# A change to a kernel

A Trainium2 kernel in Tile. Each change is traced through the code before it is run; then its result is given, and at the end why.

## The inputs

From the reference program:

~~~python
kernel_name = 'mk_conv_preact_d4_conv_nhwc128_e787d1'
~~~

The reference program's inputs, by name, type and shape:

~~~text
x: float32 [2, 128, 128, 128]
L0_conv_Wq: float32 [128, 128]
L0_conv_bq: float32 [128]
L0_conv_Wk: float32 [128, 128]
L0_conv_bk: float32 [128]
L0_conv_Wv: float32 [128, 128]
L0_conv_bv: float32 [128]
L0_conv_Wp: float32 [128, 128]
L0_conv_bp: float32 [128]
L0_conv_bias_table: float32 [2209, 4]
L1_conv_w1: float32 [128, 128, 16, 2]
L1_conv_w2: float32 [128, 128, 16, 2]
L1_conv_ff_w0: float32 [128, 512]
L1_conv_ff_b0: float32 [512]
L1_conv_ff_w1: float32 [512, 128]
L1_conv_ff_b1: float32 [128]
L1_conv_ln_g: float32 [128]
L1_conv_ln_b: float32 [128]
L2_conv_Wf: float32 [128, 128]
L2_conv_bf: float32 [128]
L2_conv_Wi: float32 [128, 128]
L2_conv_bi: float32 [128]
L2_conv_Wd: float32 [128, 128]
L2_conv_bd: float32 [128]
L2_conv_A_real: float32 [64, 7, 7]
L2_conv_A_imag: float32 [64, 7, 7]
L2_conv_B_real: float32 [64, 7, 7]
L2_conv_B_imag: float32 [64, 7, 7]
L3_conv_W_in: float32 [512, 128]
L3_conv_conv_w: float32 [256, 1, 3, 3]
L3_conv_conv_b: float32 [256]
L3_conv_x_proj_w: float32 [4, 40, 256]
L3_conv_dt_proj_w: float32 [4, 256, 8]
L3_conv_dt_proj_b: float32 [4, 256]
L3_conv_A_logs: float32 [1024, 16]
L3_conv_Ds: float32 [1024]
L3_conv_ln_w: float32 [256]
L3_conv_ln_b: float32 [256]
L3_conv_W_out: float32 [128, 256]
~~~

## The kernel

This version passes the check below. Parts that the changes do not touch are left out, as marked.

~~~python
import math
from contextlib import ExitStack, contextmanager
import numpy as np
import concourse.bass as bass
import concourse.tile as tile
from concourse import mybir
F32 = mybir.dt.float32
AF = mybir.ActivationFunctionType
ALU = mybir.AluOpType
PSUM = bass.MemoryType.PSUM
DRAM = bass.MemoryType.DRAM
P = 128
NB = 2
C = 128
HW = 128
# ... lines 16 to 20 left out
class Consts:
    def __init__(self, ctx, tc, ins):
        nc = tc.nc
        pool = ctx.enter_context(tc.tile_pool(name="consts", bufs=1))
        self.ident = pool.tile([P, P], F32, name="ident")
        nc.sync.dma_start(self.ident, ins["c_ident"])
# ... lines 27 to 32 left out
def rsqrt_of(nc, out, in_, eps, mhalf):
    nc.gpsimd.tensor_scalar(out, in_, eps, None, ALU.add)
    nc.gpsimd.tensor_tensor(out, out, mhalf, ALU.pow)
def group_affine(tc, cs, small, psum, stats, scale, shift, tag, ps_tag="gn_ps"):
# ... lines 37 to 44 left out
    nc.vector.tensor_tensor(dev, mv[:, 0:1], mean, ALU.subtract)
    var = small.tile([P, 1], F32, name=f"gn_var_{tag}", tag="gn_var")
    nc.vector.scalar_tensor_tensor(var, dev, dev, mv[:, 1:2], ALU.mult, ALU.add)
# ... lines 48 to 51 left out
    rsqrt_of(nc, scale, gvar, 1e-5, cs.mhalf[:, 0:1])
    nc.vector.tensor_scalar(shift, mean, scale, -1.0, ALU.mult, ALU.mult)
def halves_affine(tc, cs, small, psum, stats, scale, shift, tag):
# ... lines 55 to 59 left out
    nc.vector.tensor_tensor(low, cs.group[:, 0:half], cs.group[:, half:P], ALU.add)
# ... lines 61 to 65 left out
    def grouped(a, name):
        ps = psum.tile([P, 512], F32, name=f"hn_{name}_ps_{tag}", tag=f"hn_{name}_ps")
        nc.tensor.matmul(ps[:, 0:2], mat, a, start=True, stop=True)
        out = small.tile([P, 2], F32, name=f"hn_{name}_{tag}", tag=f"hn_{name}")
        nc.vector.tensor_copy(out, ps[:, 0:2])
# ... lines 71 to 78 left out
    nc.vector.tensor_tensor(dev, mv[:, :, 0], mean, ALU.subtract)
    nc.vector.tensor_tensor(dev, dev, dev, ALU.mult)
    nc.vector.tensor_tensor(dev, dev, mv[:, :, 1], ALU.add)
    var = merged(grouped(dev, "var"), "var")
    mean = merged(mean, "mean")
    rsqrt_of(nc, scale, var, 1e-5, cs.mhalf[:, 0:1])
    nc.vector.tensor_scalar(shift, mean, scale, -1.0, ALU.mult, ALU.mult)
@contextmanager
def in_order(tc):
# ... lines 88 to 94 left out
    last = {}
    for i in traced[start:]:
        prev = last.get(i.engine)
# ... lines 98 to 103 left out
        last[i.engine] = i
def layer0(tc, cs, ins, x, x1, stats1):
    nc = tc.nc
    NH, HD, WS, HS = 4, 32, 16, 8
# ... lines 108 to 110 left out
    with ExitStack() as ctx:
# ... lines 112 to 128 left out
        bias = w.tile([P, 2, NH, 1024], F32, name="relbias")
        tab = ins["table_rev"]
        for qt in range(2):
            for h in range(NH):
                for r in range(4):
# ... lines 134 to 140 left out
                    nc.scalar.dma_start(
                        bias[p0 : p0 + 32, qt, h, :].rearrange("p (a b) -> p a b", b=32), src
# ... lines 143 to 150 left out
        nc.vector.tensor_tensor(rowb, rowps[:, 0:P], bprow, ALU.add)
# ... lines 152 to 161 left out
        def stats_group(b, blk, g, ps, tag):
            xl = stats[b, blk]
            tps = ps.tile([P, 4, P], F32, name=f"xt_{b}_{blk}_{g}", tag=tag)
            for j in range(4):
                nc.tensor.transpose(tps[:, j, :], xl[:, 4 * g + j, :], cs.ident)
            nc.vector.bn_stats(stats[b][:, blk * 2 + g, :], tps.rearrange("p a b -> p (a b)"))
# ... lines 168 to 182 left out
        def strip_group(b, k, half, g, ps, tag):
            xl, flip = xs_[b, k, half]
            sc, sh = affine[b]
            tps = ps.tile([P, 4, P], F32, name=f"xq_{b}_{k}_{half}_{g}", tag=tag)
            for j in range(4):
                r = 4 * g + j
                nc.tensor.transpose(tps[:, j, :], xl[:, 7 - r if flip else r, :], cs.ident)
            r = 8 * half + 4 * g
            nc.vector.tensor_scalar(
                xs_[b, k][:, r : r + 4, HS : HS + HW], tps, sc, sh, ALU.mult, ALU.add
# ... lines 193 to 197 left out
        def keys(b, k, j):
# ... lines 199 to 206 left out
            nc.vector.tensor_scalar(
                kc[b, k].rearrange("p a b -> p (a b)")[:, cols], kps[:, 0:384],
                bcol["k"], None, ALU.add,
# ... lines 210 to 219 left out
        held = {}
        def residual(m):
# ... lines 222 to 229 left out
            nc.gpsimd.tensor_tensor(
                xres, xres, rowb.unsqueeze(1).to_broadcast([P, 2, C]), ALU.add
# ... lines 232 to 243 left out
        def queries(m):
# ... lines 245 to 255 left out
            nc.vector.tensor_scalar(
                turned(qT), qps[:, 0:256].rearrange("p (a q) -> p a q", q=P),
                bcol["q"], qscale, ALU.add, ALU.mult,
# ... lines 259 to 288 left out
        def biased(u, g, h):
# ... lines 290 to 297 left out
            nc.vector.tensor_tensor_reduce(
                v["s", qt][:, h, cols], v["sps", qt, g][h], bias[:, qt, h, cols],
                op0=ALU.add, op1=ALU.min, scale=-1.0, scalar=3.0e38,
                accum_out=v["nm", qt][:, g, h : h + 1],
            )
        def exponentials(u):
# ... lines 304 to 307 left out
            for h in range(NH):
                nc.scalar.activation(
                    s[:, h, :], s[:, h, :], AF.Exp, bias=nm[:, 2, h : h + 1], scale=-1.0,
                    accum_out=v["sums"][:, qt, h : h + 1],
                )
        def turn(u, c):
# ... lines 314 to 319 left out
            for j in range(4):
                k0 = (4 * g + j) * P
                nc.tensor.transpose(tps[:, j, :], v["s", qt][:, h, k0 : k0 + P], cs.ident)
# ... lines 323 to 351 left out
        def spread(m):
            v = held[m]
            rps = ps_m.tile([P, 512], F32, name=f"rps_{m}", tag="misc")
            for qt in range(2):
                nc.tensor.matmul(
                    rps[:, qt * P : (qt + 1) * P], v["recx"][:, qt, :], cs.ident,
# ... lines 358 to 370 left out
        def project(m):
# ... lines 372 to 381 left out
            nc.vector.tensor_tensor(
                xo, pps[:, 0:256].rearrange("p (a c) -> p a c", c=C), v["xres"], ALU.add
# ... lines 384 to 389 left out
        def measure(m):
            b, wh, ww = wins[m]
            v = held.pop(m)
            xps = ps_m.tile([P, 512], F32, name=f"xps_{m}", tag="misc")
            for qt in range(2):
                nc.tensor.transpose(xps[:, qt * P : (qt + 1) * P], v["xo"][:, qt, :], cs.ident)
            nc.vector.bn_stats(stats1[b][:, wh * NW + ww, :], xps[:, 0:256])
# ... lines 397 to 436 left out
        slots = 2 * len(wins)
        with in_order(tc):
# ... lines 439 to 450 left out
            for u in range(-1, slots + 3):
# ... lines 452 to 496 left out
                if second:
                    spread(m)
# ... lines 499 to 504 left out
                if first:
                    measure(m - 1)
                if live:
                    background(u)
def layer1(tc, cs, ins, x1, x2, stats1, stats2):
    nc = tc.nc
    NM, NCOMP, HID = 16, 32, 512
    with ExitStack() as ctx:
# ... lines 513 to 542 left out
        for b in range(NB):
            gts = []
            with tc.tile_pool(name=f"l1_x_{b}", bufs=3) as xpool, \
                 tc.tile_pool(name=f"l1_f_{b}", bufs=2) as fpool, \
                 tc.tile_pool(name=f"l1_psa_{b}", bufs=2, space=PSUM) as psa:
                for d in range(2):
                    f = fpool.tile([P, 48, HW], F32, name=f"f_{b}_{d}", tag="f")
                    for blk in range(8):
# ... lines 551 to 556 left out
                        for g in range(2):
# ... lines 558 to 562 left out
                            n1 = n0 + 8 * g
                            nc.scalar.activation(
                                f[:, :, n1 : n1 + 8].rearrange("c k n -> c n k"), fps,
                                AF.Copy, scale=sc[:, b : b + 1],
                            )
                    nc.vector.tensor_scalar(f[:, 0, :], f[:, 0, :], sh0[:, b : b + 1], None, ALU.add)
# ... lines 569 to 581 left out
                    for g in range(8):
                        tps = psa.tile([P, 4, P], F32, name=f"gtp_{b}_{d}_{g}", tag="gtps")
                        for j in range(4):
                            n0 = 4 * (4 * g + j)
                            nc.tensor.transpose(
                                tps[:, j, :], gm[:, n0 : n0 + 4, :].rearrange("o n k -> o (n k)"), cs.ident
# ... lines 588 to 593 left out
            with tc.tile_pool(name=f"l1_acc_{b}", bufs=1) as accp, \
# ... lines 595 to 598 left out
                for d in (1, 0):
                    for g in range(32):
# ... lines 601 to 608 left out
                        else:
                            part = acc[:, 4 * g : 4 * g + 4, :]
                            nc.vector.tensor_tensor(part, part, ips, ALU.add)
                for tb in range(32):
                    t = f"{b}_{tb}"
                    xr = mp.tile([P, 4, C], F32, name=f"xr1_{t}", tag="xr1")
                    nc.sync.dma_start(xr, x1[b, 4 * tb : 4 * tb + 4].rearrange("r w c -> w r c"))
                    h1 = mp.tile([P, 4, 512], F32, name=f"h1_{t}", tag="h1")
                    src = acc[:, 4 * tb : 4 * tb + 4, :].rearrange("o h w -> o (h w)")
                    for j in range(4):
                        hps = psb.tile([P, 512], F32, name=f"hps_{t}_{j}", tag="hps")
                        nc.tensor.matmul(hps, fw0[:, j * P : (j + 1) * P], src, start=True, stop=True)
                        nc.scalar.activation(h1[:, j, :], hps, AF.Relu, bias=fb0[:, j : j + 1])
# ... lines 622 to 630 left out
                    nc.vector.tensor_tensor(h2, ops, wide(rows["ff_b1"]), ALU.add)
                    st = mp.tile([P, 4, 6], F32, name=f"st1_{t}", tag="st1")
                    mv = mp.tile([P, 4, 2], F32, name=f"mv1_{t}", tag="mv1")
                    for r in range(4):
                        nc.vector.bn_stats(st[:, r, :], h2[:, r, :])
# ... lines 636 to 638 left out
                    for r in range(4):
                        nc.vector.tensor_scalar(
                            h2[:, r, :], h2[:, r, :], mv[:, r, 0:1], rstd[:, r : r + 1],
                            ALU.subtract, ALU.mult,
                        )
                    nc.gpsimd.tensor_tensor(xr, xr, wide(rows["ln_b"]), ALU.add)
                    nc.vector.tensor_tensor(h2, h2, wide(rows["ln_g"]), ALU.mult)
                    xo = mp.tile([P, 4, C], F32, name=f"xo1_{t}", tag="xo1")
                    nc.vector.tensor_tensor(xo, h2, xr, ALU.add)
                    xps = psc.tile([P, 4, P], F32, name=f"xps1_{t}", tag="xps1")
                    for r in range(4):
                        nc.tensor.transpose(xps[:, r, :], xo[:, r, :], cs.ident)
                    xps = xps.rearrange("p a b -> p (a b)")
                    nc.vector.bn_stats(stats2[b][:, tb, :], xps)
                    xT = mp.tile([P, 512], F32, name=f"xT1_{t}", tag="xT1")
                    nc.scalar.copy(xT, xps)
                    nc.sync.dma_start(x2[b, :, 512 * tb : 512 * tb + 512], xT)
def layer2(tc, cs, ins, x2, x3, stats2, stats3):
    nc = tc.nc
    HC = C // 2
    N = 512
    STEPS = HW * HW // (2 * N)
    with ExitStack() as ctx:
# ... lines 662 to 674 left out
        one_col = w.tile([P, 1], F32, name="one_col")
        nc.gpsimd.memset(one_col, 1.0)
        eps_col = w.tile([P, 1], F32, name="eps_col")
        nc.gpsimd.memset(eps_col, 1e-8)
        minus = w.tile([P, P], F32, name="minus")
        nc.vector.tensor_scalar(minus, cs.ident, -1.0, None, ALU.mult)
# ... lines 681 to 692 left out
        bias = w.tile([P, NB, 3, 2], F32, name="bias")
        with tc.tile_pool(name="l2_gn_ps", bufs=1, space=PSUM) as gps:
            for b in range(NB):
# ... lines 696 to 699 left out
                for r in range(2):
                    cols = slice(r * HC, (r + 1) * HC)
                    for p0 in (0, HC):
                        nc.tensor.matmul(
                            aps[p0 : p0 + HC, r, :], cs.ident[:, cols], st, start=True, stop=True
# ... lines 705 to 708 left out
                                start=True, stop=True,
                            )
                nc.vector.tensor_copy(aff[:, :, b, :], aps)
                nc.vector.tensor_tensor(bias[:, b], bcol, bps, ALU.add)
                nc.vector.tensor_scalar(bias[:, b, 0], bias[:, b, 0], 2.0, None, ALU.add)
                nc.vector.tensor_scalar(wg[:, b], wcat, st[:, 0:1], None, ALU.mult)
        ps_g = pool("l2_ps_g", 2, space=PSUM)
        ps_a = pool("l2_ps_a", 1, space=PSUM)
        ps_s = pool("l2_ps_s", 1, space=PSUM)
        halves = ((0, 0), (HC, 1))
        held = {}
        V, A = nc.vector, nc.scalar
        def over(a, n=NB):
            return a.unsqueeze(1).to_broadcast([P, n, N])
        def pairs(a):
            return a.unsqueeze(1).to_broadcast([P, 2, NB, N])
        def both(a):
            return a.unsqueeze(1).unsqueeze(1).to_broadcast([P, 2, NB, N])
        def tile_of(i, name, shape, pl=one, tag=None):
            held.setdefault(i, {})[name] = t = pl.tile(shape, F32, name=f"{name}_{i}", tag=tag or f"l2{name}")
            return t
        D, W, H = [P, 2, NB, N], [P, NB, N], [P, N]
        def load(i):
            xT = tile_of(i, "xT", [P, NB, 2 * N], two)
            p0 = 2 * N * i
            for b in range(NB):
                nc.sync.dma_start(xT[:, b, :], x2[b, :, p0 : p0 + 2 * N])
            tab = tile_of(i, "tab", [P, 2 * N])
            nc.sync.dma_start(tab, ins["c_fft"][:, p0 : p0 + 2 * N])
        def load_halves(i):
            xh = tile_of(i, "xh", D, two)
            for q, h in halves:
                p0 = 2 * N * i + N * h
                for r in range(2):
                    nc.sync.dma_start(
                        xh[q : q + HC, r],
# ... lines 745 to 751 stand in the diff
                    nc.sync.dma_start(
                        x3[:, r * HC : (r + 1) * HC, p0 : p0 + N].rearrange("b c n -> c b n"),
                        xh[q : q + HC, r],
                    )
        def kernels(i, j, name):
            ps = tile_of(i, name, [P, 2, N], ps_a, "l2aps")
            for r in range(2):
                for q, h in halves:
                    nc.tensor.matmul(
                        ps[q : q + HC, r, :], ker[:, j, r, :], held[i]["tab"][:, h * N : (h + 1) * N],
                        start=True, stop=True,
                    )
            return ps
        def gate(i, j, r):
            ps = tile_of(i, f"g{j}{r}", W, ps_g, "l2gps")
            for b in range(NB):
                for q, h in halves:
                    nc.tensor.matmul(
                        ps[q : q + HC, b, :], wg[:, b, j, r * HC : (r + 1) * HC],
                        held[i]["xT"][:, b, h * N : (h + 1) * N], start=True, stop=True,
                    )
        def gated(i, j, r, out, func):
            for b in range(NB):
                A.activation(out[:, r, b], held[i][f"g{j}{r}"][:, b], func, bias=bias[:, b, j, r : r + 1])
        def front(i):
            h = lambda n: held[i][n]
            def a1():
                ps = kernels(i, 0, "aps")
                A.activation(tile_of(i, "sq", [P, 2, N]), ps, AF.Square)
            def a2():
                V.tensor_tensor(tile_of(i, "mag", H), h("sq")[:, 0], h("sq")[:, 1], ALU.add)
            def a3():
                A.activation(h("mag"), h("mag"), AF.Sqrt, bias=eps_col)
            def a4():
                V.tensor_scalar(tile_of(i, "rec", H), h("mag"), 1e-8, None, ALU.add)
            def a5():
                V.reciprocal(h("rec"), h("rec"))
            def a6():
                A.activation(h("mag"), h("mag"), AF.Sigmoid)
            def a7():
                V.scalar_tensor_tensor(h("rec"), h("mag"), 0.95, h("rec"), ALU.mult, ALU.mult)
            def a8():
                V.tensor_tensor(tile_of(i, "ar", [P, 2, N], two), h("aps"), over(h("rec"), 2), ALU.mult)
            def a9():
                A.activation(tile_of(i, "sq", [P, 2, N]), h("ar"), AF.Square)
            def a10():
                V.tensor_tensor(tile_of(i, "al", H, two), h("sq")[:, 0], h("sq")[:, 1], ALU.add)
                kernels(i, 1, "bps")
            def a11():
                A.copy(tile_of(i, "br", [P, 2, N]), h("bps"))
            def f1(r):
                if r == 0:
                    tile_of(i, "f", D, two)
                gated(i, 0, r, h("f"), AF.Sigmoid)
            def i1(r):
                if r == 0:
                    tile_of(i, "ig", D)
                gated(i, 1, r, h("ig"), AF.Sigmoid)
            def d1(r):
                if r == 0:
                    tile_of(i, "e", D)
                gated(i, 2, r, h("e"), AF.Abs)
            def d2(r):
# ... lines 815 to 839 stand in the diff
                        scale=aff[:, r, b, 0:1], bias=aff[:, r, b, 1:2],
                    )
            def v1():
                V.tensor_tensor(tile_of(i, "v", D, two), h("xn"), both(h("br")[:, 0]), ALU.mult)
            def v2():
                V.tensor_tensor(h("xn"), h("xn"), both(h("br")[:, 1]), ALU.mult)
            def v3():
                V.tensor_tensor(h("v")[:, 0], h("v")[:, 0], h("xn")[:, 1], ALU.subtract)
            def v4():
                V.tensor_tensor(h("v")[:, 1], h("v")[:, 1], h("xn")[:, 0], ALU.add)
            def v5():
                V.tensor_tensor(h("v"), h("v"), h("ig"), ALU.mult)
# ... lines 852 to 861 stand in the diff
            f, x = v["f"], v["v"]
            ar, ai = v["ar"][:, 0], v["ar"][:, 1]
# ... lines 864 to 872 stand in the diff
            def last(r):
# ... lines 874 to 906 stand in the diff
                lambda: tt(q, q, d, M),
# ... lines 908 to 917 stand in the diff
            load_halves(0)
            for i in range(-1, STEPS):
                if i + 2 < STEPS and i >= 0:
                    load(i + 2)
                elif i < 0:
                    load(1)
                    load_halves(1)
                ahead = front(i + 1) if i + 1 < STEPS else []
                behind = back(i) if i >= 0 else []
                n = max(len(behind), 1)
                for j in range(n):
                    if behind:
# ... lines 930 to 939 stand in the diff
    VEC = (3, 4, 5, 6, 7, 8)
    with ExitStack() as ctx:
        pool = lambda name, bufs, **kw: ctx.enter_context(tc.tile_pool(name=name, bufs=bufs, **kw))
        w = pool("l3a_w", 1)
        two = pool("l3a_two", 2)
        three = pool("l3a_three", 3)
        ps_t = pool("l3a_ps_t", 2, space=PSUM)
        ps_z = pool("l3a_ps_z", 2, space=PSUM)
        ps_c = pool("l3a_ps_c", 2, space=PSUM)
        win = w.tile([P, 256], F32, name="win")
        nc.sync.dma_start(win, ins["winT"][:, 0:256])
        cw = w.tile([P, len(MAT), 256], F32, name="cw")
        nc.sync.dma_start(cw.rearrange("p t e -> p (t e)"), rows_of(ins["conv_w_t"], len(MAT) * 256))
        cv = w.tile([P, 9, 2], F32, name="cv")
        nc.sync.dma_start(cv.rearrange("p t e -> p (t e)"), cols_of(ins["conv_w_t"], 9 * 256))
        cb = w.tile([P, 2], F32, name="cb")
        nc.sync.dma_start(cb, cols_of(ins["L3_conv_conv_b"], 256))
        nc.vector.tensor_tensor(
            cw, cw, win.unsqueeze(1).to_broadcast([P, len(MAT), 256]), ALU.mult
        )
        for b in range(NB):
            for hg in range(4):
                xpad = two.tile([P, 34, 130], F32, name=f"xpad_{b}_{hg}", tag="xpad")
                nc.gpsimd.memset(xpad[:, :, 0:1], 0.0)
                nc.gpsimd.memset(xpad[:, :, 129:130], 0.0)
                if hg == 0:
                    nc.gpsimd.memset(xpad[:, 0:1, 1:129], 0.0)
                if hg == 3:
                    nc.gpsimd.memset(xpad[:, 33:34, 1:129], 0.0)
                r = max(32 * hg - 1, 0)
                end = min(32 * hg + 33, HW)
                while r < end:
                    n = min(8, end - r)
                    xl = two.tile([P, 8, HW], F32, name=f"x3l_{b}_{hg}_{r}", tag="x3l")
                    nc.sync.dma_start(
                        xl[:, 0:n, :].rearrange("c r w -> c (r w)"), x3[b, :, r * HW : (r + n) * HW]
                    )
                    p0 = r - 32 * hg + 1
                    nc.scalar.activation(
                        xpad[:, p0 : p0 + n, 1:129], xl[:, 0:n, :], AF.Identity,
                        bias=sh[:, b : b + 1], scale=sc[:, b : b + 1],
# ... lines 981 to 983 left out
                for e in range(2):
# ... lines 985 to 999 left out
                    for g in range(4):
# ... lines 1001 to 1011 left out
                        for i, tap in enumerate(VEC):
                            dy, dx = tap // 3, tap % 3
                            r = 8 * g + dy
                            nc.vector.scalar_tensor_tensor(
                                acc, xz[:, r : r + 8, dx : dx + HW], cv[:, tap, e : e + 1],
                                cps if i == 0 else acc, ALU.mult, ALU.add,
                            )
                        nc.scalar.activation(
                            xwe[:, :, 8 * g : 8 * g + 8, :].rearrange("p g r w -> p r g w"),
                            acc.rearrange("p r (g w) -> p r g w", w=32),
                            AF.Silu, bias=cb[:, e : e + 1],
                        )
                for wg in range(4):
                    t = f"{b}_{hg}_{wg}"
                    xv = two.tile([P, 2, 32, 32], F32, name=f"xv_{t}", tag="xv")
                    for e in range(2):
                        nc.gpsimd.tensor_copy(xv[:, e], xw[e][:, wg].rearrange("p h w -> p w h"))
                        nc.sync.dma_start(
                            xs[0, b, hg, wg, :, e, :], xw[e][:, wg].rearrange("p h w -> p (h w)")
                        )
                        nc.sync.dma_start(
                            xs[1, b, hg, wg, :, e, :], xv[:, e].rearrange("p w h -> p (w h)")
                        )
                    xt = two.tile([P, 8, 256], F32, name=f"xt_{t}", tag="xt")
                    for g in range(4):
                        tps = ps_t.tile([P, 2, 2, P], F32, name=f"xtps_{t}_{g}", tag="x3t")
                        for j in range(2):
                            for e in range(2):
                                h0 = 4 * (2 * g + j)
                                nc.tensor.transpose(
                                    tps[:, j, e, :],
                                    xw[e][:, wg, h0 : h0 + 4, :].rearrange("p h w -> p (h w)"),
                                    cs.ident,
# ... lines 1045 to 1049 left out
def layer3_scan(tc, cs, ins, xs, xst, ys):
    nc = tc.nc
    NS, DR, NX, T = 16, 8, 40, 512
    with ExitStack() as ctx:
# ... lines 1054 to 1064 left out
        tc.keep_in_program_order(
            nc.scalar.preload_act_table_set("natural_log_exp_and_others")
# ... lines 1067 to 1082 left out
        nc.vector.tensor_tensor(dsk[:, 0], dsk[:, 0], dsk[:, 1], ALU.add)
        na = w.tile([P, 4, 32], F32, name="na")
        nc.sync.dma_start(na, ins["A_logs_t"])
        nc.scalar.activation(na, na, AF.Exp)
# ... lines 1087 to 1096 left out
        held = {}
# ... lines 1098 to 1102 left out
        def load_x(i):
# ... lines 1104 to 1106 left out
            nc.sync.dma_start(xc, xs[k % 2, b, hg, wg, :, :, sub * T : sub * T + T])
# ... lines 1108 to 1125 left out
            def f(i):
                k = parts[i][1]
                v = held[i]
                if e == 0:
                    v["xps"] = ps_m.tile([P, T], F32, name=f"xdps_{tag_of(i)}", tag="misc")
                nc.tensor.matmul(
                    v["xps"][0:NX, :], xpw[:, k, e, :], v["xc"][:, e, :],
                    start=(e == 0), stop=(e == 1),
                )
# ... lines 1135 to 1140 left out
            nc.sync.dma_start(v["cd"], xd[DR + NS : NX, :])
            v["xd"] = xd
        def turn_b(i):
            v = held[i]
            v["bps"] = ps_m.tile([P, 4, NX], F32, name=f"btps_{tag_of(i)}", tag="misc")
            for j in range(4):
                nc.tensor.transpose(
                    v["bps"][:, j, :], v["xd"][0:NX, j * P : (j + 1) * P], cs.ident[0:NX, 0:NX]
                )
        def turned_b(i):
            v = held[i]
            v["bt"] = two.tile([P, 4, NX], F32, name=f"bt_{tag_of(i)}", tag="bt")
            nc.vector.tensor_copy(v["bt"], v["bps"])
        def ranks(e):
            def f(i):
                k = parts[i][1]
                v = held[i]
                ps = ps_m.tile([P, T], F32, name=f"dtps_{tag_of(i)}_{e}", tag="misc")
                nc.tensor.matmul(
                    ps, dtw[:, k, e * P : (e + 1) * P], v["xd"], start=True, stop=True
                )
                v.setdefault("dps", []).append(ps)
            return f
        def softplus_a(i):
            v = held[i]
            ae = one.tile([P, 2, T], F32, name=f"ae_{tag_of(i)}", tag="ae")
            for e in range(2):
                nc.scalar.activation(ae[:, e, :], v["dps"][e], AF.Abs)
            nc.scalar.activation(ae, ae, AF.Exp, scale=-1.0)
            v["ae"] = ae
        def softplus_b(i):
            v = held[i]
            up = one.tile([P, 2, T], F32, name=f"up_{tag_of(i)}", tag="up")
            nc.vector.tensor_scalar(up, v["ae"], 1.0, None, ALU.add)
            v["up"] = up
        def softplus_c(i):
            v = held[i]
# ... lines 1178 to 1197 stand in the diff
            for n in range(4):
                src = bass.AP(dd.tensor, dd.offset, [[T, 32], [32 * T, 8], [1, T]])
                nc.sync.dma_start(db[32 * n : 32 * n + 32], src)
            cb = two.tile([P, 4, T], F32, name=f"cb_{t}", tag="cb")
            cd = v["cd"]
            for n in range(4):
                src = bass.AP(cd.tensor, cd.offset + n * T, [[0, 32], [4 * T, 4], [1, T]])
                nc.sync.dma_start(cb[32 * n : 32 * n + 32], src)
            v["db"], v["cb"] = db, cb
        def turn(g):
            def f(i):
                v = held[i]
                tps = ps_m.tile([P, 2, 2, P], F32, name=f"dltps_{tag_of(i)}_{g}", tag="misc")
                for j in range(2):
                    for e in range(2):
                        p0 = (2 * g + j) * P
                        nc.tensor.transpose(tps[:, j, e, :], v["dl"][:, e, p0 : p0 + P], cs.ident)
                v.setdefault("tps", []).append(tps)
            return f
        def turned(g):
            def f(i):
                v = held[i]
                if g == 0:
                    v["du"] = two.tile([P, 4, 256], F32, name=f"du_{tag_of(i)}", tag="du")
                nc.vector.tensor_tensor(
                    v["du"][:, 2 * g : 2 * g + 2, :], v["ut"][:, 2 * g : 2 * g + 2, :],
                    v["tps"][g].rearrange("p j e d -> p j (e d)"), ALU.mult,
                )
            return f
        def skip(e):
            def f(i):
                k = parts[i][1]
                v = held[i]
                if e == 0:
                    v["ysb"] = one.tile([P, 2, T], F32, name=f"ysb_{tag_of(i)}", tag="ysb")
                ysb, yps = v["ysb"], v["yps"]
                if k < 2:
                    nc.vector.scalar_tensor_tensor(
                        ysb[:, e, :], v["xc"][:, e, :], dsk[:, 0, k, e : e + 1], yps[e],
                        ALU.mult, ALU.add,
                    )
                else:
                    nc.vector.tensor_copy(ysb[:, e, :], yps[e])
            return f
        def unturn(g):
            def f(i):
                v = held[i]
                tps = ps_m.tile([P, 2, 2, P], F32, name=f"ytps_{tag_of(i)}_{g}", tag="misc")
                for j in range(2):
                    for e in range(2):
                        p0 = (2 * g + j) * P
                        nc.tensor.transpose(tps[:, j, e, :], v["ysb"][:, e, p0 : p0 + P], cs.ident)
                v.setdefault("ytps", []).append(tps)
            return f
        def store(i):
            b, k, s, sub = parts[i]
            v = held.pop(i)
            yt = one.tile([P, 4, 256], F32, name=f"yt_{tag_of(i)}", tag="yt")
            for g in range(2):
                nc.scalar.copy(
                    yt[:, 2 * g : 2 * g + 2, :], v["ytps"][g].rearrange("p j e d -> p j (e d)")
                )
            i0 = 8 * s + 4 * sub
            if k % 2 == 0:
                dst = ys[b, k].rearrange("(i j) d -> j i d", j=P)[:, i0 : i0 + 4, :]
            else:
                dst = ys[b, k].rearrange("(j i) d -> j i d", i=P)[:, i0 : i0 + 4, :]
            nc.sync.dma_start(dst, yt)
        steps = [
            (-15, "end", load_x), (-10, "end", load_u),
# ... lines 1268 to 1275 stand in the diff
        ]
        def at(g, place):
            for r, where, step in steps:
                i, rest = divmod(g - r, 8)
                if where == place and rest == 0 and 0 <= i < len(parts):
                    step(i)
        def exponentials(g):
            i, s = divmod(g, 8)
            q, e = divmod(s, 2)
            k = parts[i][1]
            da = three.tile([P, 4, T], F32, name=f"da_{tag_of(i)}_{s}", tag="da")
            for j in range(4):
                c = 8 * q + 4 * e + j
                nc.scalar.activation(
                    da[:, j, :], held[i]["db"][:, 4 * e + j, :], AF.Exp, scale=na[:, k, c : c + 1]
                )
            held[i][("da", s)] = da
        def products(g):
            i, s = divmod(g, 8)
            q, half = divmod(s, 2)
            v = held[i]
            but = five.tile([P, 2, 8, 4, 32], F32, name=f"but_{tag_of(i)}_{s}", tag="but")
            v[("but", q, half)] = but
            bt = v["bt"]
            du = v["du"].rearrange("p t (g c) -> p t g c", c=32)
            for j in range(2):
# ... lines 1302 to 1308 stand in the diff
                        )
                    else:
                        nc.scalar.activation(
                            but[:, j, :, n, :], du[:, tb], AF.Copy, scale=bt[:, tb, c : c + 1]
                        )
        def sums(g):
            i, s = divmod(g, 8)
            q, e = divmod(s, 2)
            v = held[i]
            if q == 0:
                v.setdefault("yps", {})[e] = ps_y.tile(
                    [P, T], F32, name=f"yps_{tag_of(i)}_{e}", tag=f"yps{e}"
                )
            hs = v.pop(("hs", s))
            for j in range(4):
                nc.tensor.matmul(
                    v["yps"][e][32 * j : 32 * j + 32, :], sel, hs[:, j, :],
                    start=(q == 0), stop=(q == 3),
                )
        def tiles(g):
            i, s = divmod(g, 8)
            q, e = divmod(s, 2)
            b, k, _, _ = parts[i]
            rev = k >= 2
            v = held[i]
            if (b, k) not in states:
                states[(b, k)] = two.tile([P, 32], F32, name=f"state_{b}_{k}", tag="state")
                nc.gpsimd.memset(states[(b, k)], 0.0)
            state = states[(b, k)]
            da = v.pop(("da", s))
            hs = three.tile([P, 4, T], F32, name=f"hs_{tag_of(i)}_{s}", tag="hs")
            c0 = 8 * q + 4 * e
            for j in range(4):
                ups = ps_u.tile([P, T], F32, name=f"ups_{tag_of(i)}_{s}_{j}", tag="ups")
                for tb in range(4):
                    nc.tensor.transpose(
                        ups[:, tb * P : (tb + 1) * P],
                        v[("but", q, tb // 2)][:, tb % 2, 4 * e + j].rearrange("p n c -> p (n c)"),
                        cs.ident,
# ... lines 1348 to 1351 left out
                nc.vector.tensor_tensor_scan(
                    o, a, u, state[:, c0 + j : c0 + j + 1], ALU.mult, ALU.add
# ... lines 1354 to 1356 left out
        def kept(g):
# ... lines 1358 to 1360 left out
            last = hs[:, :, 0:1] if k >= 2 else hs[:, :, T - 1 : T]
            nc.scalar.copy(states[(b, k)][:, 4 * s : 4 * s + 4].unsqueeze(2), last)
# ... lines 1363 to 1369 left out
        slots = 8 * len(parts)
        with in_order(tc):
            for g in range(-15, slots + 7):
# ... lines 1373 to 1377 left out
                at(g, "mid")
# ... lines 1379 to 1389 left out
                at(g, "end")
def layer3_out(tc, cs, ins, x3, ys, out, sc, sh):
    nc = tc.nc
    D = 256
    with ExitStack() as ctx:
# ... lines 1395 to 1397 left out
        ps = pool("l3c_ps", 2, space=PSUM)
        wz = w.tile([P, D], F32, name="wz")
# ... lines 1400 to 1402 left out
        lnw = w.tile([P, D], F32, name="lnw")
        nc.sync.dma_start(lnw, rows_of(ins["L3_conv_ln_w"], D))
        lnb = w.tile([P, D], F32, name="lnb")
        nc.sync.dma_start(lnb, rows_of(ins["L3_conv_ln_b"], D))
        wide = lambda a: a.unsqueeze(1).to_broadcast([P, 4, D])
        for b in range(NB):
            for it in range(32):
# ... lines 1410 to 1413 left out
                yl = two.tile([P, 4, 4, D], F32, name=f"yl_{t}", tag="yl")
# ... lines 1415 to 1419 left out
                nc.scalar.activation(
                    xT, xl, AF.Identity, bias=sh[:, b : b + 1], scale=sc[:, b : b + 1]
                )
                z = two.tile([P, 4, D], F32, name=f"z_{t}", tag="z")
                for g in range(2):
                    zps = ps.tile([P, 2, D], F32, name=f"zps_{t}_{g}", tag="zps")
# ... lines 1426 to 1428 left out
                y = two.tile([P, 4, D], F32, name=f"y_{t}", tag="y")
                nc.gpsimd.tensor_tensor(yl[:, 0], yl[:, 0], yl[:, 2], ALU.add)
                nc.vector.tensor_tensor(y, yl[:, 1], yl[:, 3], ALU.add)
                nc.vector.tensor_tensor(y, y, yl[:, 0], ALU.add)
                st = two.tile([P, 4, 6], F32, name=f"st3_{t}", tag="st3")
                mv = two.tile([P, 4, 2], F32, name=f"mv3_{t}", tag="mv3")
                for r in range(4):
                    nc.vector.bn_stats(st[:, r, :], y[:, r, :])
# ... lines 1437 to 1439 left out
                for r in range(4):
                    nc.vector.tensor_scalar(
                        y[:, r, :], y[:, r, :], mv[:, r, 0:1], rstd[:, r : r + 1],
                        ALU.subtract, ALU.mult,
                    )
                nc.vector.tensor_tensor(y, y, wide(lnw), ALU.mult)
                nc.gpsimd.tensor_tensor(y, y, wide(lnb), ALU.add)
                nc.vector.tensor_tensor(y, y, z, ALU.mult)
                yT = two.tile([P, 4, 2, P], F32, name=f"yT_{t}", tag="yT")
                for g in range(2):
                    yps = ps.tile([P, 2, 2, P], F32, name=f"yTp_{t}_{g}", tag="yTp")
                    for j in range(2):
                        for e in range(2):
                            nc.tensor.transpose(
                                yps[:, j, e, :], y[:, 2 * g + j, e * P : (e + 1) * P], cs.ident
                            )
                    nc.scalar.copy(yT[:, 2 * g : 2 * g + 2], yps)
                ops = ps.tile([P, 4, C], F32, name=f"ops3_{t}", tag="ops3")
                for r in range(4):
                    nc.tensor.matmul(ops[:, r, :], xl[:, r, :], cs.ident, start=True, stop=False)
# ... lines 1460 to 1466 left out
def program(tc, ins, out):
    nc = tc.nc
    with ExitStack() as ctx:
        dram = ctx.enter_context(tc.tile_pool(name="scratch", bufs=1, space=DRAM))
        cs = Consts(ctx, tc, ins)
# ... lines 1472 to 1475 left out
        xs = dram.tile([2, NB, 4, 4, P, 2, 1024], F32, name="xs")
# ... lines 1477 to 1490 left out
        layer3_conv(tc, cs, ins, x3, xs, xst, sc, sh)
        layer3_scan(tc, cs, ins, xs, xst, ys)
# ... lines 1493 to 1563 left out
~~~

## The check

Each version is built for the chip and then run in the instruction-level simulator with its race detector on. The run must end, and the outputs must be finite and agree with the reference within bounds. A version can fail by a data race, a semaphore race, a deadlock, NaN or inf, wrong values, a read of memory that it has not written, or a refusal by the build. The simulator fills memory that was never written with NaN and refuses most reads of bytes that still belong to an earlier tile. Tile gives a tile its slot at its first write; tiles of one tag take their slots in the order in which the code first writes them, while other ready work may be reordered; a deadlock over slots is found when the kernel is built.

## Change 1, to the kernel above

~~~diff
--- before.py
+++ after.py
@@ -745,7 +745,7 @@
                         x2[:, r * HC : (r + 1) * HC, p0 : p0 + N].rearrange("b c n -> c b n"),
                     )
         def store(i):
-            xh = held.pop(i)["xh"]
+            xh = held[i]["xh"]
             for q, h in halves:
                 p0 = 2 * N * i + N * h
                 for r in range(2):
@@ -815,25 +815,31 @@
                 if r == 0:
                     tile_of(i, "s", D)
                 gated(i, 2, r, h("s"), AF.Relu)
-            def d3():
-                nc.scalar.preload_act_table_set("natural_log_exp_and_others")
-                A.activation(h("e"), h("e"), AF.Exp, scale=-1.0)
-            def d4():
-                A.activation(tile_of(i, "up", D), h("e"), AF.Identity, bias=one_col)
-            def d5():
-                A.activation(tile_of(i, "ln", D), h("up"), AF.Ln)
-                V.scalar_tensor_tensor(h("up"), h("up"), -1.0, h("e"), ALU.add, ALU.subtract)
+            def d3(r):
+                if r == 0:
+                    nc.scalar.preload_act_table_set("natural_log_exp_and_others")
+                A.activation(h("e")[:, r], h("e")[:, r], AF.Exp, scale=-1.0)
+            def d4(r):
+                if r == 0:
+                    tile_of(i, "up", D)
+                A.activation(h("up")[:, r], h("e")[:, r], AF.Identity, bias=one_col)
+            def d5(r):
+                if r == 0:
+                    tile_of(i, "ln", D)
+                A.activation(h("ln")[:, r], h("up")[:, r], AF.Ln)
+            def c5():
+                V.scalar_tensor_tensor(h("e"), h("up"), -1.0, h("e"), ALU.add, ALU.subtract)
             def d6(r):
                 ps = tile_of(i, f"sp{r}", W, ps_s, "l2sps")
                 for b in range(NB):
                     nc.tensor.matmul(ps[:, b], cs.ident, h("s")[:, r, b], start=True, stop=False)
                     nc.tensor.matmul(ps[:, b], cs.ident, h("ln")[:, r, b], start=False, stop=False)
-                    nc.tensor.matmul(ps[:, b], minus, h("up")[:, r, b], start=False, stop=True)
+                    nc.tensor.matmul(ps[:, b], minus, h("e")[:, r, b], start=False, stop=True)
             def d7(r):
                 V.scalar_tensor_tensor(h("ig")[:, r], h(f"sp{r}"), 0.1, h("ig")[:, r], ALU.mult, ALU.mult)
             def n1(r):
                 if r == 0:
-                    tile_of(i, "xn", D, tag="l2e")
+                    tile_of(i, "xn", D, tag="l2up")
                 for b in range(NB):
                     A.activation(
                         h("xn")[:, r, b], h("xh")[:, r, b], AF.Identity,
@@ -852,10 +858,10 @@
             g = lambda j, r: (lambda: gate(i, j, r))
             k = lambda f, r: (lambda: f(r))
             return [
-                a1, g(0, 0), a2, g(0, 1), a3, a4, a5, a6, k(f1, 0), k(f1, 1), g(1, 0), a7, a8,
-                g(1, 1), a9, k(i1, 0), a10, k(i1, 1), g(2, 0), a11, g(2, 1), k(d1, 0), k(d2, 0),
-                k(d1, 1), k(d2, 1), d3, d4, d5, k(d6, 0), k(n1, 0), k(d7, 0), k(d6, 1), k(n1, 1),
-                k(d7, 1), v1, v2, v3, v4, v5,
+                g(2, 0), k(d1, 0), k(d2, 0), g(2, 1), k(d1, 1), k(d2, 1), a1, k(d3, 0), k(d3, 1),
+                a2, k(d4, 0), k(d4, 1), k(d5, 0), k(d5, 1), g(0, 0), a3, a4, g(0, 1), c5, a5, a6,
+                k(d6, 0), k(f1, 0), g(1, 0), k(f1, 1), g(1, 1), a7, k(i1, 0), a8, k(i1, 1), a9,
+                k(n1, 0), k(d7, 0), k(d6, 1), a10, k(n1, 1), a11, k(d7, 1), v1, v2, v3, v4, v5,
             ]
         def back(i):
             v = held[i]
@@ -864,9 +870,6 @@
             t, d, u, t2, S, p, q, b = (
                 tile_of(i, n, W) for n in ("t", "d", "u", "t2", "S", "p", "q", "b")
             )
-            m1 = tile_of(i, "m1", D)
-            m2 = tile_of(i, "m2", D, tag="l2s")
-            hv = tile_of(i, "hv", D, tag="l2ln")
             tt, stt = V.tensor_tensor, V.scalar_tensor_tensor
             sq = lambda o, a: A.activation(o, a, AF.Square)
             M, AD, SU = ALU.mult, ALU.add, ALU.subtract
@@ -874,33 +877,44 @@
                 ps = tile_of(i, f"xs{r}", W, ps_s, "l2sps")
                 for n in range(NB):
                     nc.tensor.matmul(ps[:, n], cs.ident, v["xh"][:, r, n], start=True, stop=False)
-                    nc.tensor.matmul(ps[:, n], cs.ident, hv[:, r, n], start=False, stop=False)
-                    nc.tensor.matmul(ps[:, n], cs.ident, m1[:, r, n], start=False, stop=True)
+                    nc.tensor.matmul(ps[:, n], cs.ident, v["hv"][:, r, n], start=False, stop=False)
+                    nc.tensor.matmul(ps[:, n], cs.ident, v["m1"][:, r, n], start=False, stop=True)
                 A.copy(v["xh"][:, r], ps)
+            def measure(r):
                 for n in range(NB):
-                    V.bn_stats(stats3[n][:, r * STEPS + i, :], ps[:, n])
+                    V.bn_stats(stats3[n][:, r * STEPS + i, :], v[f"xs{r}"][:, n])
+                if r == 1:
+                    store(i)
+                    if i + 2 < STEPS:
+                        load_halves(i + 2)
+            v["end"] = [lambda: last(0), lambda: measure(0), lambda: last(1), lambda: measure(1)]
+            end = held[i - 1]["end"] if i else 4 * [lambda: None]
             return [
+                end[0],
                 lambda: tt(t, f[:, 0], f[:, 1], AD),
                 lambda: (tt(t, t, over(ar), M), sq(u, t)),
                 lambda: tt(d, f[:, 0], f[:, 1], M),
                 lambda: (tt(d, d, over(v["al"]), M), sq(q, d)),
-                lambda: tt(m1, x, both(ar), M),
+                end[1],
+                end[2],
                 lambda: tt(u, u, d, SU),
                 lambda: (tt(t2, u, d, SU), sq(S, t2)),
-                lambda: tt(m2, x, both(ai), M),
                 lambda: tt(p, t, t2, M),
+                lambda: stt(b, t, 1.0, u, AD, AD),
                 lambda: stt(S, q, -2.0, S, M, AD),
                 lambda: (tt(S, p, S, M), sq(q, p)),
-                lambda: stt(b, t, 1.0, u, AD, AD),
                 lambda: (tt(u, d, u, M), sq(t2, u)),
-                lambda: tt(m1[:, 0], m1[:, 0], m2[:, 1], SU),
-                lambda: tt(m1[:, 1], m1[:, 1], m2[:, 0], AD),
+                end[3],
+                lambda: tt(tile_of(i, "m1", D), x, both(ar), M),
+                lambda: tt(tile_of(i, "m2", D, tag="l2up"), x, both(ai), M),
                 lambda: tt(p, p, u, SU),
                 lambda: stt(p, p, 1.0, b, AD, M),
                 lambda: tt(b, p, q, AD),
                 lambda: tt(q, q, d, M),
                 lambda: (tt(u, q, t2, SU), sq(q, S), sq(t2, u)),
-                lambda: tt(m1, m1, f, M),
+                lambda: tt(v["m1"][:, 0], v["m1"][:, 0], v["m2"][:, 1], SU),
+                lambda: tt(v["m1"][:, 1], v["m1"][:, 1], v["m2"][:, 0], AD),
+                lambda: tt(v["m1"], v["m1"], f, M),
                 lambda: tt(S, S, u, SU),
                 lambda: stt(S, S, 1.0, b, AD, M),
                 lambda: tt(b, S, q, AD),
@@ -908,10 +922,8 @@
                 lambda: tt(q, q, t2, SU),
                 lambda: tt(t, d, b, M),
                 lambda: stt(q, q, 1.0, t, AD, SU),
-                lambda: tt(hv, x, pairs(q), M),
-                lambda: tt(m1, m1, pairs(b), M),
-                lambda: last(0),
-                lambda: last(1),
+                lambda: tt(tile_of(i, "hv", D, tag="l2ln"), x, pairs(q), M),
+                lambda: tt(v["m1"], v["m1"], pairs(b), M),
             ]
         with in_order(tc):
             load(0)
@@ -930,10 +942,8 @@
                         behind[j]()
                     for step in ahead[len(ahead) * j // n : len(ahead) * (j + 1) // n]:
                         step()
-                if i >= 0:
-                    store(i)
-                    if i + 2 < STEPS:
-                        load_halves(i + 2)
+            for step in held[STEPS - 1]["end"]:
+                step()
 def layer3_conv(tc, cs, ins, x3, xs, xst, sc, sh):
     nc = tc.nc
     MAT = (0, 1, 2)
@@ -1178,20 +1188,29 @@
             dl = one.tile([P, 2, T], F32, name=f"dl_{tag_of(i)}", tag="dl")
             nc.scalar.activation(dl, v["up"], AF.Ln)
             v["dl"] = dl
-        def softplus_d(i):
-            v = held[i]
-            nc.vector.scalar_tensor_tensor(v["ae"], v["up"], -1.0, v["ae"], ALU.add, ALU.subtract)
+        def softplus_d(e):
+            def f(i):
+                v = held[i]
+                ps = v["dps"][e]
+                nc.vector.scalar_tensor_tensor(ps, ps, 0.0, v["ae"][:, e, :], ALU.max, ALU.add)
+            return f
         def softplus_e(e):
             def f(i):
-                dl, dps = held[i]["dl"], held[i]["dps"]
+                v = held[i]
+                ps = v["dps"][e]
                 nc.vector.scalar_tensor_tensor(
-                    dl[:, e, :], dps[e], 0.0, dl[:, e, :], ALU.max, ALU.add
-                )
+                    ps, v["up"][:, e, :], -1.0, ps, ALU.add, ALU.subtract
+                )
+            return f
+        def softplus_f(e):
+            def f(i):
+                v = held[i]
+                dl = v["dl"][:, e, :]
+                nc.vector.tensor_tensor(dl, dl, v["dps"][e], ALU.subtract)
             return f
         def spread(i):
             v = held[i]
             t = tag_of(i)
-            nc.vector.tensor_tensor(v["dl"], v["dl"], v["ae"], ALU.subtract)
             dd = dr.tile([2, P, T], F32, name=f"dd_{t}", tag="dd")
             nc.sync.dma_start(dd.rearrange("e p t -> p e t"), v["dl"])
             db = two.tile([P, 8, T], F32, name=f"db_{t}", tag="db")
@@ -1268,8 +1287,9 @@
             (-10, 1, project(0)), (-10, 2, project(1)), (-9, "head", projected),
             (-8, 0, turn_b), (-8, 1, ranks(0)), (-8, 2, ranks(1)),
             (-7, "head", softplus_a), (-7, 0, turned_b), (-7, 2, softplus_b),
-            (-6, "mid", softplus_c), (-6, 0, softplus_d),
-            (-5, 0, softplus_e(0)), (-5, 1, softplus_e(1)), (-5, 2, spread),
+            (-6, "mid", softplus_c), (-6, 0, softplus_d(0)), (-6, 1, softplus_d(1)),
+            (-6, 2, softplus_e(0)), (-6, 3, softplus_e(1)),
+            (-5, 0, softplus_f(0)), (-5, 1, softplus_f(1)), (-5, 2, spread),
             (-4, 0, turn(0)), (-4, 1, turn(1)), (-3, 0, turned(0)), (-3, 1, turned(1)),
             (9, 3, skip(0)), (10, 3, skip(1)), (13, 2, unturn(0)), (13, 3, unturn(1)),
             (14, "head", store),
@@ -1302,7 +1322,7 @@
                 tb = 2 * half + j
                 for n in range(4):
                     c = DR + 4 * q + n
-                    if n == 3:
+                    if n == 3 and (tb < 3 or q % 2):
                         nc.gpsimd.tensor_tensor(
                             but[:, j, :, n, :], du[:, tb],
                             bt[:, tb, c : c + 1].unsqueeze(2).to_broadcast([P, 8, 32]), ALU.mult,
~~~

### Trace

1. Hunks in order.
 - `store`: `held.pop(i)` becomes `held[i]`.
 - `d3`, `d4`, `d5` go per half; new `c5` writes `e` on VectorE instead of `up`; `d6` reads `e`; `xn` moves from tag `l2e` to `l2up`.
 - The `front` list is reordered (PSUM tags `l2gps`, `l2aps`, `l2sps`).
 - `back`: `m1`, `m2`, `hv` are created late; `m2` moves from `l2s` to `l2up`; `last` is split into `last` and `measure`; the end of step i runs inside step i+1, with `store` and `load_halves`.
 - The loop tail becomes a drain of `held[STEPS - 1]["end"]`.
 - Scan: `softplus_d/e/f` use `dps` in PSUM as scratch; the step table changes; `products` moves some n = 3 work from GpSimd to ScalarE.

2. Interleaving. The new `front` list has 9 + 12 + 10 + 12 = 43 entries: g20 0, d1/d2 at 1, 2, 4, 5, g21 3, a1 6, d3 7-8, a2 9, d4 10-11, d5 12-13, g00 14, a3 15, a4 16, g01 17, c5 18, a5 19, a6 20, d6(0) 21, f1 22 and 24, g10 23, g11 25, a7 26, i1 27 and 29, a8 28, a9 30, n1(0) 31, d7(0) 32, d6(1) 33, a10 34, n1(1) 35, a11 36, d7(1) 37, v1-v5 38-42. The `back` list has 34: end 0, 5, 6, 14; `m1` 15, `m2` 16, readers of `m2` 22-23, f product 24, `hv` 32, last `m1` product 33. Slot j runs back[j], then front[43j//34 : 43(j+1)//34]. So d4(0) falls at j=8, d5(0) at j=10, c5 at j=15, d6(0) at j=17, n1(0) at j=25, d7(0) and d6(1) at j=26, a10 at j=27, v4 at j=33.

3. Tag `l2up`, taken as one buffer. Does an owner still have a use after the next owner's first write? `up(i+1)` is written j=8-9, read by Ln at j=10-11 and by c5 at j=15; `m2(i)` is written j=16 and last read at j=23; `xn(i+1)` is written j=25 and last read by v4 at j=33; `up(i+2)` comes at j=8 of the next trip. In trip -1 only `up(0)`, then `xn(0)` occur. The three lifetimes are disjoint.

4. Tag `l2ln`: `ln(i+1)` runs from j=10 to d6(1) at j=26; `hv(i)` is written j=32 and read by `last(0)` at j=0 and `last(1)` at j=6 of the next trip, before `ln(i+2)` at j=10. `m1(i)` is read until that j=6 and `m1(i+1)` is written at j=15. `e` runs from j=1 to j=26, `s` from j=2 to j=26, with no other tenant now. All fit with one buffer.

5. PSUM. `l2sps`, one buffer: `xs0(i-1)` j=0, read by the copy and `measure(0)` at j=5; `xs1` j=6, read at j=14; `sp0(i+1)` j=17, read by d7(0) at entry 32; `sp1` entry 33, read at entry 37, before the next j=0. `l2gps`, two buffers: g00 (14) follows d2(0) (2), g01 (17) follows d2(1) (5), g10 (23) follows f1(0) (22), g11 (25) follows f1(1) (24), and the next g20/g21 follow i1 (27, 29). `l2aps`: the second tile is written in a10 (34), after a8 (28) read the first. Readers of one bank by ScalarE and VectorE are kept apart by tile dependencies.

6. Can the sync queue close a cycle? Trip i issues `load(i + 2)` first; `tab` is drawn from `one`, whose buffer count is left out. With one buffer, `tab(i+2)` waits for `kernels(i, 1, "bps")` of front(i+1), entry 34. Behind it on sync now stand `store(i-1)` and `load_halves(i+1)` from j=14, and n1(0), entry 31, needs `xh(i+1)`. This resembles a deadlock, since 31 precedes 34.
 Follow entry 34: its matmuls are on TensorE, need `tab(i+1)`, `ker` and the slot freed by a8. Ahead of them on TensorE is d6(1), which needs `s`, `ln`, `e` and the slot freed by d7(0). d7(0) on VectorE needs `sp0` and `ig`, and follows a8 and back steps up to j=26. Those need ScalarE squares no later than j=21, ahead of n1(0) at j=25. Nothing reads `xn` before v1 (38). So ScalarE stalls at n1(0), TensorE still reaches a10, `tab(i+2)` loads, then the store and `xh(i+1)`, and n1(0) resumes. No cycle, only a stall.

7. `xh`, in `two`: `xh(i+1)` takes the slot of `xh(i-1)`, whose last access is `store(i-1)`, issued just before it inside `measure(1)`. The store reads what `A.copy(v["xh"][:, r], ps)` wrote at j=0 and j=6. In trip 0 the ends are no-ops and `xh(1)` came from trip -1; in trip 1 the end of step 0 registers `xh(2)` at j=14, before n1(0) looks it up at j=25. In trip STEPS-2, `load_halves(STEPS-1)` is issued; after that `i + 2 < STEPS` is false. The drain stores the last step. Every `stats3` column `r * STEPS + i` is still written once.

8. Names. `v["m1"]`, `v["m2"]`, `v["hv"]` and `v["xs0"]` are all entered by `tile_of` in `held[i]`, the same dict as `v`, before use; `held[i - 1]["end"]` survives because `store` no longer pops `held`. `f(i)` is read at j=24 while `f(i+1)` starts at j=18, in `two`; `v(i)` until j=32 against `v(i+1)` at j=30, also `two`; `ar` and `al` likewise.

9. Values in layer 2. c5 gives e = (up - 1) - e, what `up` held before, and `minus` now multiplies `e`. Ln read only `up`, which c5 leaves alone. `b = t + 1 + u` moved to j=10: `u` became u-d at j=7 and changes next at j=13, `t` is not touched, so the value stands. `m1` times `f` still follows both combinations with `m2`. a4 reads `mag` (16) before a6 overwrites it (20). `sq` is rewritten in a9 (30), after a2 (9).

10. Activation tables. The preload sits before the first Exp; Exp, Identity, Ln follow, with only `Square` from `back` between, then Sqrt at entry 15 and Sigmoid. The Trainium skill's ScalarE page says a back end pass puts a load before each activation that needs one, so the regrouping changes cost only.

11. Scan softplus. `softplus_d`: ps = max(x, 0) + ae; `softplus_e`: ps = (up - 1) - ps; `softplus_f`: dl = ln - ps = ln + max(x, 0) + ae - (up - 1), the former sum. For x far below zero max is 0 and the correction is still formed from ae alone. Each instruction has one PSUM tensor input, and `softplus_d` and `softplus_e` have fp32 PSUM output, which the Trainium skill's PSUM page allows for VectorE. Abs at (-7, "head") has read `dps` before -6. `dps` was last read at (-5, 0/1), and still is, so "misc" rotation gains no lifetime. `ae` and `up` are next written at +1, after their reads at -6. Place 3 is already served for `skip`.

12. `products`: for tb = 3 and even q the n = 3 column now takes the existing ScalarE branch, `du[:, tb]` times `bt[:, tb, c : c + 1]`, the same [P, 8, 32] product. That engine already writes the other n of the same `but` tile, so no new slot order arises.

13. Space: `xn` and `m2` move between tags of the same shape D; nothing grows.

14. Weighing. The riskiest new access is `load_halves(i + 2)` queued behind `tab`; it closes because `kernels(i, 1, "bps")` depends on nothing after n1(0). The next, `m2` in `l2up`, closes at c5 (j=15) against j=16. The left-out bodies of `in_order` and the pools leave some doubt. The forecast is a pass.

Verdict before the run: it passes the check (chance of passing: 84 in 100).

### Result

The version passed the check. It also gave the right result on a Trainium2 chip.

## Why change 1 passed

A near version deadlocked:

~~~text
DeadlockException: Deadlock detected!
Tile tab_2_42810 (needed by I-42811, InstDMACopy from kernel.py::737) is waiting for a slot of tag 'l2tab' of pool 'l2_one' (bufs=1); all of that tag's slots are held by tab_1_42685.
Tile m2_0_42821 (needed by I-42893, InstTensorTensor from kernel.py::912) is waiting for a slot of tag 'l2s' of pool 'l2_one' (bufs=1); all of that tag's slots are held by s_1_42834.
Tile sp1_1_42943 (needed by I-42944, InstMatmult from kernel.py::835) is waiting for a slot of tag 'l2sps' of pool 'l2_ps_s' (bufs=1); all of that tag's slots are held by sp0_1_42896.
[cut]
~~~

From that version to this one (the hunks that bear on the fault; 3 others are left out):

~~~diff
--- before.py
+++ after.py
@@ -871,7 +871,4 @@
                 tile_of(i, n, W) for n in ("t", "d", "u", "t2", "S", "p", "q", "b")
             )
-            m1 = tile_of(i, "m1", D)
-            m2 = tile_of(i, "m2", D, tag="l2s")
-            hv = tile_of(i, "hv", D, tag="l2ln")
             tt, stt = V.tensor_tensor, V.scalar_tensor_tensor
             sq = lambda o, a: A.activation(o, a, AF.Square)
@@ -909,6 +906,6 @@
                 lambda: (tt(u, d, u, M), sq(t2, u)),
                 end[3],
-                lambda: tt(m1, x, both(ar), M),
-                lambda: tt(m2, x, both(ai), M),
+                lambda: tt(tile_of(i, "m1", D), x, both(ar), M),
+                lambda: tt(tile_of(i, "m2", D, tag="l2up"), x, both(ai), M),
                 lambda: tt(p, p, u, SU),
                 lambda: stt(p, p, 1.0, b, AD, M),
~~~

The place most easily broken is the first write of `m2`, back slot 16 of 34. The passing line is `tt(tile_of(i, "m2", D, tag="l2up"), x, both(ai), M)`. With one buffer per tag, `up(i+1)` has its last read in `c5` at j=15, `m2(i)` is last read at j=23, and `xn(i+1)` takes the slot at j=25, so each owner is finished before the next writes.

The near version used `tag="l2s"`. `s_1` is written from j=2 and read until `d6(1)` at j=26. The message shows the ring: `m2_0_42821` waits for `s_1_42834`, and `sp1_1_42943` waits for `sp0_1_42896`. `s_1` is released only after `d6(1)`, which needs the `sp1` slot; `sp0` is released by `d7(0)`, which stands behind the `m2` write on VectorE. `tab_2_42810` is downstream: `tab_1` is last read in `a10`, behind `d6(1)` on TensorE.

The rule comes from the stated check and the message: a slot is given at the first write, so the tag decides, and calling `tile_of` late is not shown to matter. That VectorE keeps the written order rests on `in_order`, whose body is only partly printed.

The trace in hindsight. The forecast was right. Step 3 decided it, by setting `c5` at j=15 against the `m2` write at j=16; a recount gives 43 front entries and 34 back entries and confirms its slots. Step 14 is false where it says `kernels(i, 1, "bps")` "depends on nothing after n1(0)": on TensorE it follows `d6(1)` (entry 33), which waits for `d7(0)` (entry 32), both after `n1(0)` (31). What closes the doubt is that neither needs `n1(0)`, as step 6 had it. Step 6 assumed one `tab` buffer; the message prints `bufs=1`. Steps 3, 4 and 6 lean on left-out pool lines, and the order relies on `in_order`. The pass settles the doubt about a `tab` cycle.

To carry over. When a software-pipelined step list is reordered, recheck each tile that borrows another's single-buffer tag: its first write must not come, in the merged order, ahead of a read of the previous owner that itself waits behind it, directly or through another single-buffer tag.
